# Embedding lookup, pairwise field products and a two-layer sigmoid MLP

A Trainium2 kernel in raw Bass, and a series of changes to it. Each change is traced through the code, then its result is given.

The pool engine gathers embedding rows into `z` for eight tiles of 128 samples; the tensor engine transposes them into PSUM, and the scalar and vector engines split them into `x_hi` and `x_lo`. Weights arrive through `sync`, are split the same way, and 116 turns of matmuls accumulate the first layer in PSUM banks. Pair products go from `pair_u` and `pair_v` through PSUM into `gram`, are transposed into `square`, added into `tail`, and transposed again as further input slices. The vector engine applies the ReLU and the second-layer weights, and the scalar engine ends with a sigmoid. `PLAN` assigns each `J`, `T`, `O`, `G`, `R` and `X` step to a unit, the tensor, scalar and vector queues follow that order, and semaphore counts such as `transposed`, `x_lo_done` and `gram_act` order the engines.

## The inputs

The reference program's inputs, by name, type and shape:

~~~text
r_x_dense: float32 [1024, 13]
r_x_sparse: int32 [1024, 26]
L0_rec_emb_tables: float32 [26, 6250, 64]
L0_rec_w1: float32 [2002, 2002]
L0_rec_b1: float32 [2002]
L0_rec_w2: float32 [2002, 1]
L0_rec_b2: float32 [1]
~~~

## The kernel

This version passes the check below.

~~~python
import concourse.bass as bass
from concourse import mybir
from contextlib import ExitStack
def product_interaction_mlp_kernel(nc, x_dense, x_sparse, emb, w1, b1, w2, b2, out):
    fp32 = mybir.dt.float32
    f32r = mybir.dt.float32r
    i32 = mybir.dt.int32
    ALU = mybir.AluOpType
    ACT = mybir.ActivationFunctionType
    AX = mybir.AxisListType
    P = 128
    BATCH, DENSE = x_dense.shape
    FIELDS, VOCAB, K = emb.shape
    HID = w1.shape[0]
    TILES = BATCH // P
    GROUP = 2
    PAIRS = FIELDS * (FIELDS - 1) // 2
    FP = FIELDS // 2
    TAIL = PAIRS + DENSE + 1
    TT = -(-TAIL // P)
    KT = FP + TT
    FIRST_PAIRS = (TT - 1) * P - DENSE - 1
    FULL = (TT - 1) * P
    HEAD = 64
    REST = PAIRS - FIRST_PAIRS - HEAD
    LOW_X = HEAD + REST
    LOW_W = slice(96, 96 + REST)
    SECOND = HEAD + 3 * REST
    PAIR_ROWS = HID - PAIRS
    HALVES = 2
    CW = [502, 500]
    HW = sum(CW)
    HSTEP = HID - HW
    CHUNKS = 4
    COL = [h * HSTEP + o for h in range(HALVES) for o in (0, CW[0])]
    WIDTH = CW * HALVES
    WIDE = 3
    EARLY_PAIRS = 2
    JOINT = [[((0,), 0, 1), ((1,), 0, 1)] + [((0, 1), k, 1) for k in range(1, FP)],
             [((2, 3), k, min(2, FP - k)) for k in range(0, FP, 2)]]
    RUNS = [[(1, [0], [0]), (0, [0], [0]), (1, [0], [1]), (0, [0], [1])]]
    RUNS += [[(1, [k], [0, 1]), (0, [k], [0, 1])] for k in (1, 2, 3)]
    RUNS += [[(0, [k], [0, 1]), (1, [k], [0, 1]), (1, [k + 1], [0, 1]), (0, [k + 1], [0, 1])] for k in (4, 6, 8)]
    RUNS += [[(0, [10], [0, 1]), (1, [10], [0, 1]), (1, [11, 12], [0, 1]), (0, [11, 12], [0, 1])]]
    CLOSE = 2
    BATCHES = [(0, 3), (3, 4), (7, 4), (11, FP - 11)]
    PARTS_OF = [(0, 7), (7, FP - 7)]
    QUAD = 32
    SIDES = 4
    APART = P // SIDES
    GB = 8
    GBANKS = APART // GB
    WARM_UP = 36
    XS = 4
    LEAD = 4
    TAIL_AFTER = {(1, 0, 9): [(0, 1)], (1, 0, 10): [(0, 0)], (2, 0, 4): [(1, 0)]}
    TURN, PIECES_OF, BATCH_OF = [], [], {}
    def add_turn(pair, h, ks, kind, tiles=None, pieces_of=None):
        TURN.append((ks, [3, 2] if h and pair == 0 else [2 * h, 2 * h + 1],
                     [GROUP * pair + b for b in (range(GROUP) if tiles is None else tiles)], kind))
        PIECES_OF.append(len(TURN) - 1 if pieces_of is None else pieces_of)
    for q, turns in enumerate(RUNS):
        for h, ks, tiles in turns:
            BATCH_OF[len(TURN)] = q
            add_turn(0, h, ks, "Z", tiles, len(TURN) - 2 if q == 0 and tiles == [1] else None)
    for pair in range(1, TILES // GROUP):
        for h in range(HALVES):
            split = pair == 1 and h == 0
            last = FP if split else KT
            for ks in [[k] for k in range(last - CLOSE)] + [list(range(last - CLOSE, last))]:
                add_turn(pair, h, ks, "Z" if split else "F")
                for tail_of in TAIL_AFTER.get((pair, h, ks[-1]), []):
                    add_turn(tail_of[0], tail_of[1], list(range(FP, KT)), "E")
    TURNS = len(TURN)
    PIECE = [(u, k) for u in range(TURNS) if PIECES_OF[u] == u for k in TURN[u][0]]
    PIECES = len(PIECE)
    FIRST_PIECE = [PIECE.index((PIECES_OF[u], TURN[u][0][0])) for u in range(TURNS)]
    FREE_AFTER = [max(v for v in range(TURNS) if PIECES_OF[v] == u) + 1 for u, _ in PIECE]
    LOADS = [(m, i) for m in range(PIECES) for i in range(2 if PIECE[m][1] == KT - 1 else 1)]
    FIRST_LOAD = [LOADS.index((m, 0)) for m in range(PIECES)] + [len(LOADS)]
    def sum_in(u, t, c):
        kind = TURN[u][3]
        if kind == "Z" and c == WIDE:
            return ("C", t, BATCH_OF[u])
        return (kind, t, c)
    def sums_of(u):
        _, cs, tiles, kind = TURN[u]
        return [sum_in(u, t, c) for c in cs for t in tiles]
    LAST_OF, FIRST_OF = {}, {}
    for u in range(TURNS):
        for s in sums_of(u):
            LAST_OF[s] = u
            FIRST_OF.setdefault(s, u)
    CLOSED = [s for u in range(TURNS) for s in sums_of(u) if LAST_OF[s] == u]
    SUMS = [s for s in CLOSED if s[0] in "EF"]
    ZSUMS = [s for s in CLOSED if s[0] == "Z" or s[0] == "C" and s[2] == 0]
    ADDED = [s for s in CLOSED if s[0] == "E" or s[0] == "C" and s[2] > 0]
    SIGNALLED = [s for s in CLOSED if s != sums_of(LAST_OF[s])[-1]]
    def kept(t, c):
        return GROUP * c + t % GROUP
    PLAN = {
        ('J', 0): [-1.0, 1.0, 2.1, 5.1, 6.1, 8.9, 10.6, 13.1, 14.6, 17.1, 18.7, 20.1, 20.7, 22.2],
        ('J', 1): [25.4, 25.8, 28.6, 29.9, 33.1, 35.0, 36.0],
        ('O', 0): [16.7, 24.3],
        ('G', 0): [24.9, 25.6, 25.8, 26.5],
        ('R', 0): [29.3],
        ('X', 0): [30.4],
        ('O', 1): [26.9, 27.7],
        ('G', 1): [30.4, 31.6, 31.7, 32.5],
        ('R', 1): [33.4],
        ('X', 1): [35.0],
        ('O', 2): [37.4, 38.8],
        ('G', 2): [41.1, 41.3, 41.9, 42.7],
        ('R', 2): [47.2],
        ('X', 2): [50.3],
        ('O', 3): [42.0, 45.9],
        ('G', 3): [48.3, 48.9, 49.5, 49.6],
        ('R', 3): [49.7],
        ('X', 3): [52.2],
        ('T', 4): [51.4, 52.2, 52.3, 54.7],
        ('O', 4): [52.3, 54.8],
        ('G', 4): [56.4, 57.0, 57.7, 59.7],
        ('R', 4): [62.0],
        ('X', 4): [64.8],
        ('T', 5): [51.7, 54.7, 55.1, 55.6],
        ('O', 5): [60.8, 61.4],
        ('G', 5): [64.3, 64.6, 64.7, 65.7],
        ('R', 5): [65.7],
        ('X', 5): [67.4],
        ('T', 6): [76.8, 78.2, 82.8, 84.6],
        ('O', 6): [85.1, 85.4],
        ('G', 6): [88.4, 88.4, 88.6, 88.7],
        ('R', 6): [88.9],
        ('X', 6): [93.5],
        ('T', 7): [70.6, 76.4, 76.5, 80.6],
        ('O', 7): [90.6, 90.9],
        ('G', 7): [94.3, 95.0, 95.5, 95.6],
        ('R', 7): [96.0],
        ('X', 7): [97.2],
    }
    WARM = []
    KINDS = "JTOGRXW"
    plan = [(int(10 * u + 0.5), KINDS.index(kind), t, q, kind)
            for (kind, t), places in PLAN.items() for q, u in enumerate(places)]
    plan += [(int(10 * u + 0.5), KINDS.index("W"), i, n, "W") for i, (u, n) in enumerate(WARM)]
    EARLY, LATE, WITHIN = {}, {}, {}
    for u, _, t, q, kind in sorted(plan):
        (EARLY if u % 10 < 5 else LATE).setdefault(u // 10, []).append((kind, t, q))
        if u % 10 >= 8:
            WITHIN.setdefault(u // 10 + 1, []).append((kind, t, q))
    FIRST = -1
    ORDER = [e for u in range(FIRST, TURNS) for e in EARLY.get(u, []) + LATE.get(u, [])]
    UNIT = {e: u for u in range(FIRST, TURNS) for e in EARLY.get(u, []) + LATE.get(u, [])}
    def count(kinds, event):
        return sum(e[0] in kinds for e in ORDER[:ORDER.index(event) + 1])
    def between(u):
        return [e for e in EARLY.get(u, []) + LATE.get(u, []) if e not in WITHIN.get(u + 1, [])]
    BANKS = 8
    SEATS = [[] for _ in range(BANKS)]
    SEAT = {}
    def sit(who, b):
        for n in (b, b + 1) if who[0] == "G" else (b,):
            SEATS[n].append(who)
        SEAT[who] = b
    wide_turns = len(BATCH_OF)
    seen = {}
    for u in range(FIRST, TURNS):
        sides = [6, 7] if u < wide_turns else [4, 5, 6, 7]
        here = [s for s in sums_of(u) if FIRST_OF[s] == u] if u >= 0 else []
        for who in here + WITHIN.get(u, []) + between(u):
            kind, t, c = who
            if kind in "OR":
                continue
            if kind == "Z":
                b = GROUP * c + t % GROUP
            elif kind == "F":
                b = GROUP * (c % 2) + t % GROUP
            elif kind == "G":
                b = min(sides[::2], key=lambda n: max(seen.get(n, n - BANKS), seen.get(n + 1, n + 1 - BANKS)))
                seen[b + 1] = len(SEAT) + 1
            else:
                b = min(sides, key=lambda n: seen.get(n, n - BANKS))
            sit(who, b)
            seen[b] = len(SEAT)
    def seated_before(who):
        out = []
        for seats in SEATS:
            n = seats.index(who) if who in seats else 0
            if n and seats[n - 1] not in out:
                out.append(seats[n - 1])
        return out
    def slices_of(event):
        kind, t, q = event
        if kind == "J":
            tiles, first, n = JOINT[t][q]
            return [(b, k) for b in tiles for k in range(first, first + n)]
        first, n = BATCHES[q]
        return [(t, k) for k in range(first, first + n)]
    def slices_event(t, k):
        if t < GROUP * EARLY_PAIRS:
            return next(("J", t // GROUP, q) for q, (tiles, first, n) in enumerate(JOINT[t // GROUP])
                        if t in tiles and first <= k < first + n)
        return next(("T", t, q) for q, (first, n) in enumerate(BATCHES) if first <= k < first + n)
    def placed(q, s):
        quad = (APART * s + GB * q) // QUAD
        m0 = GB * q % QUAD
        return slice(QUAD * quad, QUAD * (quad + 1)), slice(m0, m0 + GB)
    SPL = 6
    RAW = 4
    def turns_before(m):
        return FREE_AFTER[m - SPL] if m >= SPL else 0
    def by_act(t):
        return (0, 1, 2, 3)
    def act_banks(t, q):
        return sum(len(by_act(b)) for b in range(t)) + sum(g <= q for g in by_act(t))
    def dve_banks(t, q):
        return GBANKS * t + q + 1 - act_banks(t, q)
    two = "p a s f b -> p f (a s) b"
    sorted_rows = "p (a s b) -> p s a b"
    emb_rows = emb.rearrange("f v k -> (f v) k")
    def row_of(i):
        return sum(FIELDS - 1 - m for m in range(i))
    with ExitStack() as ctx:
        def sb(name, shape, dt):
            return ctx.enter_context(nc.sbuf_tensor(name, shape, dt))
        def sem(name):
            return ctx.enter_context(nc.semaphore(name))
        idx = sb("idx", [P, TILES, FIELDS], i32)
        ident = sb("ident", [P, P], fp32)
        dense = sb("dense", [P, TILES, DENSE], fp32)
        w2b = sb("w2b", [P, HALVES, HW], fp32)
        b2b = sb("b2b", [TILES, 1], fp32)
        z = sb("z", [P, 2, FIELDS * K], fp32)
        x_hi = sb("x_hi", [P, XS, KT, P], f32r)
        x_lo = sb("x_lo", [P, XS, KT, P], f32r)
        pair_u = sb("pair_u", [P, APART // 2, SIDES, QUAD, 2], f32r)
        pair_v = sb("pair_v", [P, APART // 2, SIDES, QUAD, 2], f32r)
        gram = sb("gram", [P, QUAD, FIELDS], fp32)
        square = sb("square", [P, FIELDS, QUAD], fp32)
        wrap = gram[:].bitcast(i32).rearrange("p (t m) f -> p t (m f)", t=QUAD)[:, 0:TILES, :]
        base = square[:].bitcast(i32).rearrange("p f m -> p (f m)").rearrange("p (t f) -> p t f", f=FIELDS)[:, 0:TILES, :]
        tail = sb("tail", [P, (TT + 1) * P], fp32)
        tail_head = tail[:, FULL:FULL + 3 * HEAD].rearrange("p (c h) -> p c h", c=3)
        tail_rest = tail[:, FULL + 3 * HEAD:FULL + 3 * HEAD + 3 * REST].rearrange("p (c r) -> p c r", c=3)
        w_raw = sb("w_raw", [P, RAW, HW], fp32)
        w_hi = sb("w_hi", [P, SPL, HW], f32r)
        w_lo = sb("w_lo", [P, SPL, HW], f32r)
        zpart = sb("zpart", [P, GROUP * CHUNKS, CW[0]], fp32)
        weighed = sb("weighed", [P, CW[0]], mybir.dt.bfloat16)
        parts = sb("parts", [P, TILES * CHUNKS], fp32)
        logits = sb("logits", [P, TILES], fp32)
        y = sb("y", [TILES, P], fp32)
        early = sb("early", [P, 1], fp32)
        ps = ctx.enter_context(nc.psum_tensor("ps", [P, BANKS, 512], fp32))
        idx_in = sem("idx_in")
        idx_rest = sem("idx_rest")
        dense_in = sem("dense_in")
        w2_in = sem("w2_in")
        b2_in = sem("b2_in")
        w_in = [sem(f"w_in{j}") for j in range(RAW)]
        base_done = sem("base_done")
        ident_zero = sem("ident_zero")
        ident_done = sem("ident_done")
        idx_step = sem("idx_step")
        idx_done = sem("idx_done")
        w2_zero = sem("w2_zero")
        gathered_j = [[sem(f"gathered_j{p}_{q}") for q in range(len(JOINT[p]))] for p in range(EARLY_PAIRS)]
        gathered = [[sem(f"gathered{z}_{q}") for q in range(len(BATCHES))] for z in range(2)]
        transposed = sem("transposed")
        x_hi_done = sem("x_hi_done")
        x_lo_done = sem("x_lo_done")
        pairs_act = sem("pairs_act")
        pairs_dve = sem("pairs_dve")
        gram_made = sem("gram_made")
        gram_act = sem("gram_act")
        gram_dve = sem("gram_dve")
        pad_zero = sem("pad_zero")
        turned = sem("turned")
        tail_done = sem("tail_done")
        w_hi_done = sem("w_hi_done")
        w_lo_done = sem("w_lo_done")
        w_used = sem("w_used")
        sum_made = sem("sum_made")
        zpart_done = sem("zpart_done")
        added = sem("added")
        weighed_done = sem("weighed_done")
        sum_done = sem("sum_done")
        y_made = sem("y_made")
        y_done = sem("y_done")
        out_done = sem("out_done")
        block = ctx.enter_context(nc.Block())
        def ahead(u):
            return [m for m in range(2, PIECES) if max(PIECE[m][0] - LEAD, turns_before(m) - 1, 0) == u]
        def bank(event):
            return ps[:, SEAT[event], :]
        def transfers(n):
            m, i = LOADS[n]
            return {FP: 4, KT - 1: 7 if i else 2}.get(PIECE[m][1], 1)
        def wanted(t, q, s):
            b = SEAT[("G", t, q)]
            of = ps[QUAD * s:QUAD * (s + 1), b:b + 2, :].rearrange("p n (m c) -> p (n m) c", c=P)
            of = of[:, :, QUAD * s:QUAD * (s + 1)].rearrange("p m (r k) -> p m r k", r=2)
            rows, at = placed(q, s)
            return gram[rows, at, :].rearrange("p m (k r) -> p m r k", r=2), of[:, :, :, 0:FP]
        def raw_count(m):
            return 16 * sum(transfers(i) for i in range(m % RAW, m + 1, RAW))
        def raw(n):
            return w_raw[0:SECOND if LOADS[n][1] else P, n % RAW, :]
        def high_of(n):
            m, i = LOADS[n]
            return w_lo[0:SECOND, m % SPL, :] if i else w_hi[:, m % SPL, :]
        def sum_ended(engine, s):
            if s in SIGNALLED:
                engine.wait_ge(sum_made, SIGNALLED.index(s) + 1)
            else:
                engine.wait_ge(w_used, LAST_OF[s] + 1)
        @block.sync
        def _(sp):
            by_tile = x_sparse.rearrange("(t p) f -> p t f", p=P)
            sp.dma_start(idx[:, 0:GROUP, :], by_tile[:, 0:GROUP, :]).then_inc(idx_in, 16)
            def load(n):
                (m, i), slot = LOADS[n], n % RAW
                u, k = PIECE[m]
                lo = min(COL[c] for c in TURN[u][1])
                cols = slice(lo, lo + HW)
                if n >= RAW:
                    sp.wait_ge(w_lo_done, n - RAW + 1)
                def put(at, first, count):
                    sp.dma_start(w_raw[at:at + count, slot, :], w1[first:first + count, cols]).then_inc(w_in[slot], 16)
                if k < FP:
                    put(0, DENSE + P * k, P)
                elif k == FP:
                    put(0, 0, DENSE)
                    sp.dma_start(w_raw[DENSE:DENSE + 1, slot, :], b1[cols].unsqueeze(0)).then_inc(w_in[slot], 16)
                    n = P - DENSE - 1
                    put(DENSE + 1, PAIR_ROWS, n // 16 * 16)
                    put(DENSE + 1 + n // 16 * 16, PAIR_ROWS + n // 16 * 16, n % 16)
                elif k < KT - 1:
                    put(0, PAIR_ROWS + P * (k - FP) - DENSE - 1, P)
                else:
                    put(0, PAIR_ROWS + FIRST_PAIRS, HEAD)
                    if i == 0:
                        put(HEAD, PAIR_ROWS + FIRST_PAIRS, HEAD)
                    else:
                        for c in range(3):
                            at = HEAD + REST * c
                            put(at, HID - REST, 16)
                            put(at + 16, HID - REST + 16, REST - 16)
            load(0)
            sp.dma_start(idx[:, GROUP:TILES, :], by_tile[:, GROUP:TILES, :]).then_inc(idx_rest, 16)
            for n in range(1, 6):
                load(n)
            for n in range(6, len(LOADS)):
                if n == 26:
                    sp.wait_ge(w2_zero, 1)
                    for h in range(HALVES):
                        o = 2 if h else 0
                        sp.dma_start(w2b[:, h, o:HW],
                                     w2[h * HSTEP + o:h * HSTEP + HW, :].rearrange("n o -> o n")
                                     .broadcast_to([P, HW - o])).then_inc(w2_in, 16)
                    sp.dma_start(b2b[:], b2.unsqueeze(0).broadcast_to([TILES, 1])).then_inc(b2_in, 16)
                if n == 14:
                    for b in range(2):
                        for s in range(SIDES):
                            sp.dma_start(dense[APART * s + b:APART * (s + 1):2, :, :],
                                         x_dense.rearrange("(t a s b) d -> s b a t d", a=APART // 2, s=SIDES, b=2)[s, b]
                                         ).then_inc(dense_in, 16)
                load(n)
            sp.wait_ge(y_done, 1)
            sp.dma_start(out.rearrange("(t p) o -> t (p o)", p=P), y[:]).then_inc(out_done, 16)
            sp.wait_ge(out_done, 16)
        @block.gpsimd
        def _(pool):
            nc.gpsimd.iota(base[:], pattern=[[0, TILES], [VOCAB, FIELDS]], base=0,
                           channel_multiplier=0).then_inc(base_done, 1)
            nc.gpsimd.memset(ident[:], 0.0).then_inc(ident_zero, 1)
            pool.wait_ge(ident_zero, 1)
            nc.gpsimd.affine_select(out=ident[:], in_=ident[:], compare_op=ALU.not_equal, fill=1.0, base=0,
                                    pattern=[[-1, P]], channel_multiplier=1).then_inc(ident_done, 1)
            def gather(t, k, done):
                for f in (2 * k, 2 * k + 1):
                    pool.indirect_dma_start(
                        out=z[:, t % 2, K * f:K * (f + 1)], out_offset=None, in_=emb_rows,
                        in_offset=bass.IndirectOffsetOnAxis(ap=idx[:, t, f:f + 1], axis=0),
                    ).then_inc(done, 16)
            pool.wait_ge(idx_done, 1)
            for pair in range(EARLY_PAIRS):
                if pair == 1:
                    pool.wait_ge(idx_done, 2)
                for q, (tiles, first, n) in enumerate(JOINT[pair]):
                    if pair:
                        pool.wait_ge(transposed, count("JTX", slices_event(tiles[-1] - GROUP, first + n - 1)))
                    for k in range(first, first + n):
                        for t in tiles:
                            gather(t, k, gathered_j[pair][q])
            for t in range(GROUP * EARLY_PAIRS, TILES):
                for q, (first, n) in enumerate(BATCHES):
                    pool.wait_ge(transposed, count("JTX", slices_event(t - GROUP, first + n - 1)))
                    for k in range(first, first + n):
                        gather(t, k, gathered[t % 2][q])
        @block.tensor
        def _(pe):
            def bank_free(who):
                for before in seated_before(who):
                    kind, t, q = before
                    if kind == "G" and q in by_act(t):
                        pe.wait_ge(gram_act, act_banks(t, q))
                    elif kind == "G":
                        pe.wait_ge(gram_dve, dve_banks(t, q))
                    elif kind in "JTX":
                        pe.wait_ge(x_lo_done, count("JTX", before))
                    elif kind == "Z" or kind == "C" and q == 0:
                        pe.wait_ge(zpart_done, ZSUMS.index(before) + 1)
                    elif kind in "CE":
                        pe.wait_ge(added, ADDED.index(before) + 1)
                    elif kind == "F":
                        pe.wait_ge(weighed_done, SUMS.index(before) + 1)
            def keep_warm(t, n):
                bank_free(("W", t, n))
                for _ in range(n):
                    nc.tensor.matmul(bank(("W", t, n))[:, 0:P], ident[:], ident[:], start=True, stop=True)
            def transpose_z(event):
                kind, t, q = event
                slices = slices_of(event)
                if kind == "J":
                    pe.wait_ge(gathered_j[t][q], 16 * 2 * len(slices))
                else:
                    pe.wait_ge(gathered[t % 2][q], 16 * 2 * len(slices) * (t // GROUP - EARLY_PAIRS + 1))
                bank_free(event)
                for j, (b, k) in enumerate(slices):
                    last = nc.tensor.transpose(bank(event)[:, P * j:P * (j + 1)],
                                               z[:, b % 2, P * k:P * (k + 1)], ident[:])
                last.then_inc(transposed, 1)
            def pair_products(t, q):
                if q == 0:
                    if t == 0:
                        pe.wait_ge(pad_zero, 1)
                    pe.wait_ge(pairs_act, len(PARTS_OF) * (t + 1))
                    pe.wait_ge(pairs_dve, len(PARTS_OF) * (t + 1))
                bank_free(("G", t, q))
                for g in range(GB):
                    row, b = GB * q + g, SEAT[("G", t, q)] + g // 4
                    last = nc.tensor.matmul(
                        ps[:, b, P * (g % 4):P * (g % 4 + 1)],
                        pair_u[:, row // 2, :, :, row % 2].rearrange("p s f -> p (s f)"),
                        pair_v[:, row // 2, :, :, row % 2].rearrange("p s f -> p (s f)"), start=True, stop=True)
                last.then_inc(gram_made, 1)
            def transpose_tail(t):
                pe.wait_ge(tail_done, t + 1)
                bank_free(("X", t, 0))
                for j in range(TT + 1):
                    last = nc.tensor.transpose(bank(("X", t, 0))[:, P * j:P * (j + 1)].rearrange(sorted_rows, s=SIDES, b=2),
                                               tail[:, P * j:P * (j + 1)], ident[:])
                last.then_inc(transposed, 1)
            def multiply(m):
                ks, cs, tiles, kind = TURN[m]
                lo = min(COL[c] for c in cs)
                def wait_x(done, t, k):
                    if k < FP and k == slices_of(slices_event(t, k))[0][1]:
                        pe.wait_ge(done, count("JTX", slices_event(t, k)))
                    if k == FP:
                        pe.wait_ge(done, count("JTX", ("X", t, 0)))
                def into(c, t):
                    return ps[:, SEAT[sum_in(m, t, c)], 0:WIDTH[c]]
                def of_w(w, c, k):
                    slot, at = (FIRST_PIECE[m] + ks.index(k)) % SPL, COL[c] - lo
                    return w[0:SECOND if k == KT - 1 and w is w_lo else P, slot, at:at + WIDTH[c]]
                def high_parts(c, t, k):
                    s = sum_in(m, t, c)
                    first = FIRST_OF[s] == m and k == ks[0]
                    if first:
                        bank_free(s)
                    wait_x(x_hi_done, t, k)
                    hi = x_hi[:, t % XS, k, :]
                    nc.tensor.matmul(into(c, t), hi, of_w(w_hi, c, k), start=first, stop=False)
                    if k < KT - 1:
                        nc.tensor.matmul(into(c, t), hi, of_w(w_lo, c, k), start=False, stop=False)
                def low_part(c, t, k):
                    s = sum_in(m, t, c)
                    end = LAST_OF[s] == m and k == ks[-1]
                    wait_x(x_lo_done, t, k)
                    if k < KT - 1:
                        low, by = x_lo[:, t % XS, k, :], of_w(w_hi, c, k)
                    else:
                        low, by = x_lo[0:SECOND, t % XS, k, :], of_w(w_lo, c, k)
                    last = nc.tensor.matmul(into(c, t), low, by, start=False, stop=end)
                    if end and s in SIGNALLED:
                        last.then_inc(sum_made, 1)
                    return last
                pe.wait_ge(w_hi_done, FIRST_LOAD[FIRST_PIECE[m] + len(ks)])
                pe.wait_ge(w_lo_done, FIRST_LOAD[FIRST_PIECE[m] + len(ks)])
                if LAST_OF[sums_of(m)[0]] == m or LAST_OF[sums_of(m)[-1]] == m:
                    for c in cs:
                        for t in tiles:
                            for k in ks:
                                high_parts(c, t, k)
                                last = low_part(c, t, k)
                        if c == cs[0]:
                            work_within(m)
                else:
                    for c in cs:
                        for t in tiles:
                            high_parts(c, t, ks[0])
                    work_within(m)
                    for c in cs:
                        for t in tiles:
                            last = low_part(c, t, ks[0])
                last.then_inc(w_used, 1)
            PARTS = {"J": lambda t, q: transpose_z(("J", t, q)), "T": lambda t, q: transpose_z(("T", t, q)),
                     "G": pair_products, "R": lambda t, q: None,
                     "X": lambda t, _: transpose_tail(t), "O": lambda t, q: None, "W": keep_warm}
            def work_within(u):
                for kind, t, q in WITHIN.get(u, []):
                    PARTS[kind](t, q)
            pe.wait_ge(ident_done, 1)
            for _ in range(WARM_UP):
                nc.tensor.matmul(ps[:, BANKS - 1, 0:P], ident[:], ident[:], start=True, stop=True)
            for u in range(FIRST, TURNS):
                if u >= 0:
                    multiply(u)
                for kind, t, q in between(u):
                    PARTS[kind](t, q)
            pe.wait_ge(sum_done, 1)
            nc.tensor.transpose(ps[0:TILES, BANKS - 1, 0:P], logits[:], ident[:]).then_inc(y_made, 1)
        @block.scalar
        def _(act):
            def split_piece(m):
                if turns_before(m):
                    act.wait_ge(w_used, turns_before(m))
                for n in range(FIRST_LOAD[m], FIRST_LOAD[m + 1]):
                    act.wait_ge(w_in[n % RAW], raw_count(n))
                    nc.scalar.copy(high_of(n), raw(n)).then_inc(w_hi_done, 1)
            def high_z(event):
                kind, t, _ = event
                slices = slices_of(event)
                act.wait_ge(transposed, count("JTX", event))
                (t, k), n = slices[0], slices[-1][1] - slices[0][1] + 1
                b = len(slices) // n
                nc.scalar.copy(x_hi[:, t % XS:t % XS + b, k:k + n, :],
                               bank(event)[:, 0:b * n * P].rearrange("p (t k b) -> p t k b", t=b, b=P)
                               ).then_inc(x_hi_done, 1)
            def pair_operands(t, q):
                first, n = PARTS_OF[q]
                if q == 0 and t >= 1:
                    act.wait_ge(gram_made, GBANKS * t)
                act.wait_ge(x_hi_done, count("JTX", slices_event(t, first + n - 1)))
                for par in range(2):
                    high = x_hi[K * par:K * (par + 1), t % XS, first:first + n, :].rearrange(
                        "p f (g b) -> p f g b", b=2)
                    at = QUAD // 2 * par + first
                    last = nc.scalar.copy(pair_u[0:K, :, :, at:at + n, :].rearrange(two), high)
                last.then_inc(pairs_act, 1)
            def read_pairs(t, q):
                if q in by_act(t):
                    if q == by_act(t)[0] and t >= 1:
                        act.wait_ge(turned, t)
                    act.wait_ge(gram_made, GBANKS * t + q + 1)
                    for s in range(SIDES):
                        to, of = wanted(t, q, s)
                        last = nc.scalar.copy(to, of)
                    last.then_inc(gram_act, 1)
            def high_tail(t):
                act.wait_ge(transposed, count("JTX", ("X", t, 0)))
                nc.scalar.copy(x_hi[:, t % XS, FP:KT, :].rearrange("p k b -> p (k b)"),
                               bank(("X", t, 0))[:, 0:TT * P])
                nc.scalar.copy(x_lo[:, t % XS, KT - 1, :], bank(("X", t, 0))[:, TT * P:(TT + 1) * P]
                               ).then_inc(x_hi_done, 1)
            def keep_z_part(s):
                kind, t, c = s
                c = WIDE if kind == "C" else c
                sum_ended(act, s)
                if kind == "Z" and t >= GROUP:
                    act.wait_ge(weighed_done, SUMS.index(("E", t - GROUP, c)) + 1)
                nc.scalar.copy(zpart[:, kept(t, c), 0:WIDTH[c]], ps[:, SEAT[s], 0:WIDTH[c]]
                               ).then_inc(zpart_done, 1)
            PARTS = {"J": lambda t, q: high_z(("J", t, q)), "T": lambda t, q: high_z(("T", t, q)),
                     "O": pair_operands, "G": read_pairs, "R": lambda t, q: None,
                     "W": lambda t, q: None,
                     "X": lambda t, _: high_tail(t)}
            act.wait_ge(ident_done, 1)
            nc.scalar.activation(early[:], ident[:, 0:1], ACT.Sigmoid)
            for m in range(2):
                split_piece(m)
            for u in range(FIRST, TURNS):
                for s in ZSUMS:
                    if LAST_OF[s] == u:
                        keep_z_part(s)
                for kind, t, q in EARLY.get(u, []):
                    PARTS[kind](t, q)
                for m in ahead(u):
                    split_piece(m)
                for kind, t, q in LATE.get(u, []):
                    PARTS[kind](t, q)
            act.wait_ge(b2_in, 16)
            act.wait_ge(y_made, 1)
            nc.scalar.activation(y[:], ps[0:TILES, BANKS - 1, 0:P], ACT.Sigmoid, bias=b2b[:]).then_inc(y_done, 1)
        @block.vector
        def _(dve):
            def make_rows(tiles, loaded, step):
                dve.wait_ge(loaded, 16)
                i, w = idx[:, tiles, :], wrap[:, tiles, :]
                nc.vector.tensor_scalar(w, i, 0, VOCAB, ALU.is_lt, ALU.mult).then_inc(idx_step, 1)
                dve.wait_ge(idx_step, step + 1)
                nc.vector.tensor_tensor(i, i, w, ALU.add).then_inc(idx_step, 1)
                dve.wait_ge(idx_step, step + 2)
                nc.vector.tensor_scalar(i, i, VOCAB - 1, 0, ALU.min, ALU.max).then_inc(idx_step, 1)
                dve.wait_ge(idx_step, step + 3)
                dve.wait_ge(base_done, 1)
                nc.vector.tensor_tensor(i, i, base[:, tiles, :], ALU.add).then_inc(idx_done, 1)
            make_rows(slice(0, GROUP), idx_in, 0)
            nc.vector.memset(tail[:, FULL + P + SECOND:], 0.0)
            nc.vector.memset(tail[:, DENSE:DENSE + 1], 1.0)
            nc.vector.memset(w2b[:, 1, 0:2], 0.0).then_inc(w2_zero, 1)
            def split_piece(m):
                for n in range(FIRST_LOAD[m], FIRST_LOAD[m + 1]):
                    dve.wait_ge(w_hi_done, n + 1)
                    high, low = high_of(n), w_lo[:, m % SPL, :]
                    if PIECE[m][1] == KT - 1:
                        at = LOW_W if LOADS[n][1] else slice(HEAD, P)
                        high, low = high[at, :], high[at, :]
                    else:
                        at = slice(0, P)
                    nc.vector.tensor_tensor(low, raw(n)[at, :], high, ALU.subtract).then_inc(w_lo_done, 1)
            def low_z(event):
                kind, t, _ = event
                slices = slices_of(event)
                dve.wait_ge(x_hi_done, count("JTX", event))
                (t, k), n = slices[0], slices[-1][1] - slices[0][1] + 1
                b = len(slices) // n
                nc.vector.tensor_tensor(x_lo[:, t % XS:t % XS + b, k:k + n, :],
                                        bank(event)[:, 0:b * n * P].rearrange("p (t k b) -> p t k b", t=b, b=P),
                                        x_hi[:, t % XS:t % XS + b, k:k + n, :],
                                        ALU.subtract).then_inc(x_lo_done, 1)
            def pair_operands(t, q):
                first, n = PARTS_OF[q]
                if q == 0 and t >= 1:
                    dve.wait_ge(gram_made, GBANKS * t)
                dve.wait_ge(x_lo_done, count("JTX", slices_event(t, first + n - 1)))
                for par in range(2):
                    at = QUAD // 2 * par + first
                    nc.vector.tensor_scalar(
                        pair_v[0:K, :, :, at:at + n, :].rearrange("p a s f b -> p (a s) f b"),
                        x_hi[K * par:K * (par + 1), t % XS, first:first + n, :].rearrange(
                            "p f (g b) -> p g f b", b=2).bitcast(fp32), 0.5, None, ALU.mult)
                    for pairs, x in ((pair_u, x_lo), (pair_v, x_hi)):
                        last = nc.vector.tensor_copy(
                            pairs[K:2 * K, :, :, at:at + n, :].rearrange("p a s f b -> p (a s) f b"),
                            x[K * par:K * (par + 1), t % XS, first:first + n, :].rearrange(
                                "p f (g b) -> p g f b", b=2))
                last.then_inc(pairs_dve, 1)
            def read_pairs(t, q):
                if q not in by_act(t):
                    if t >= 1:
                        dve.wait_ge(turned, t)
                    dve.wait_ge(gram_made, GBANKS * t + q + 1)
                    for s in range(SIDES):
                        to, of = wanted(t, q, s)
                        last = nc.vector.tensor_copy(to, of)
                    last.then_inc(gram_dve, 1)
            def make_tail(t):
                if t == 0:
                    dve.wait_ge(dense_in, 16 * 2 * SIDES)
                dve.wait_ge(gram_act, act_banks(t, GBANKS - 1))
                if t >= 1:
                    dve.wait_ge(tail_done, t)
                nc.vector.transpose(square[:].rearrange("p j (k r) -> p j r k", r=2),
                                    gram[:].rearrange("p (r m) j -> p j r m", r=2)).then_inc(turned, 1)
                if t >= 1:
                    dve.wait_ge(transposed, count("JTX", ("X", t - 1, 0)))
                nc.vector.tensor_copy(tail[:, 0:DENSE], dense[:, t, :])
                dve.wait_ge(turned, t + 1)
                for i in range(FIELDS - 1):
                    for lo, hi in ((0, FIRST_PAIRS), (FIRST_PAIRS, PAIRS - REST), (PAIRS - REST, PAIRS)):
                        first, end = max(lo, row_of(i)), min(hi, row_of(i + 1))
                        if first >= end:
                            continue
                        j, n = i + 1 + first - row_of(i), end - first
                        right, below = square[:, i, j:j + n], square[:, j:j + n, i]
                        if lo == 0:
                            to = tail[:, DENSE + 1 + first:DENSE + 1 + end]
                        else:
                            right = right.unsqueeze(1).broadcast_to([P, 3, n])
                            below = below.unsqueeze(1).broadcast_to([P, 3, n])
                            to = (tail_rest if hi == PAIRS else tail_head)[:, :, first - lo:end - lo]
                        last = nc.vector.tensor_tensor(to, right, below, ALU.add)
                last.then_inc(tail_done, 1)
            def low_tail(t):
                dve.wait_ge(x_hi_done, count("JTX", ("X", t, 0)))
                nc.vector.tensor_tensor(x_lo[:, t % XS, FP:KT - 1, :].rearrange("p k b -> p (k b)"),
                                        bank(("X", t, 0))[:, 0:FULL],
                                        x_hi[:, t % XS, FP:KT - 1, :].rearrange("p k b -> p (k b)"),
                                        ALU.subtract)
                last = x_lo[0:LOW_X, t % XS, KT - 1, :]
                nc.vector.tensor_tensor(last, bank(("X", t, 0))[0:LOW_X, TT * P:(TT + 1) * P], last,
                                        ALU.subtract).then_inc(x_lo_done, 1)
            def add_kept(s):
                kind, t, c = s
                c = WIDE if kind == "C" else c
                whole = zpart[:, kept(t, c), 0:WIDTH[c]]
                if kind == "C" and s[2] > 1 or kind == "E" and c == WIDE:
                    before = ("C", t, (s[2] if kind == "C" else len(RUNS)) - 1)
                    dve.wait_ge(added, ADDED.index(before) + 1)
                else:
                    dve.wait_ge(zpart_done, ZSUMS.index(("C", t, 0) if kind == "C" else ("Z", t, c)) + 1)
                sum_ended(dve, s)
                nc.vector.tensor_tensor(whole, ps[:, SEAT[s], 0:WIDTH[c]], whole, ALU.add).then_inc(added, 1)
                return whole
            def second_layer(s):
                kind, t, c = s
                n = SUMS.index(s)
                if n == 0:
                    dve.wait_ge(w2_in, 32)
                if kind == "E":
                    acc = add_kept(s)
                    dve.wait_ge(added, ADDED.index(s) + 1)
                else:
                    acc = ps[:, SEAT[s], 0:WIDTH[c]]
                    sum_ended(dve, s)
                if n:
                    dve.wait_ge(weighed_done, n)
                at = CW[0] * (c % 2)
                nc.vector.scalar_tensor_tensor(
                    out=weighed[:, 0:WIDTH[c]], in0=acc, scalar=0.0,
                    in1=w2b[:, c // 2, at:at + WIDTH[c]], op0=ALU.max, op1=ALU.mult,
                    accum_out=parts[:, CHUNKS * t + c:CHUNKS * t + c + 1]).then_inc(weighed_done, 1)
            PARTS = {"J": lambda t, q: low_z(("J", t, q)), "T": lambda t, q: low_z(("T", t, q)),
                     "O": pair_operands, "G": read_pairs, "R": lambda t, _: make_tail(t),
                     "W": lambda t, q: None,
                     "X": lambda t, _: low_tail(t)}
            split_piece(0)
            for pairs in (pair_u, pair_v):
                pads = pairs[:].bitcast(fp32).rearrange("p a s (r k) b -> p (a s) r (k b)", r=2)
                last = nc.vector.memset(pads[:, :, :, 2 * FP:], 0.0)
            last.then_inc(pad_zero, 1)
            split_piece(1)
            make_rows(slice(GROUP, TILES), idx_rest, 3)
            for u in range(FIRST, TURNS):
                for s in CLOSED:
                    if LAST_OF[s] == u and s in SUMS:
                        second_layer(s)
                    elif LAST_OF[s] == u and s in ADDED:
                        add_kept(s)
                for kind, t, q in EARLY.get(u, []):
                    PARTS[kind](t, q)
                for m in ahead(u):
                    split_piece(m)
                for kind, t, q in LATE.get(u, []):
                    PARTS[kind](t, q)
            dve.wait_ge(weighed_done, len(SUMS))
            nc.vector.tensor_reduce(out=logits[:], in_=parts[:].rearrange("p (t c) -> p t c", c=CHUNKS),
                                    axis=AX.X, op=ALU.add).then_inc(sum_done, 1)
_INS = ['r_x_dense', 'r_x_sparse', 'L0_rec_emb_tables', 'L0_rec_w1', 'L0_rec_b1', 'L0_rec_w2', 'L0_rec_b2']
_OUTS = [((1024, 1), 'float32')]
def kernel(**inputs):
    import numpy as _np
    import concourse.bacc as _bacc
    from concourse import mybir as _mybir
    from concourse.bass_utils import run_bass_kernel_spmd as _run
    nc = _bacc.Bacc("TRN2", target_bir_lowering=False, num_devices=1)
    arrays, args = {}, []
    for name in _INS:
        a = _np.ascontiguousarray(inputs[name])
        arrays[f"in_{name}_dram"] = a
        args.append(nc.dram_tensor(f"in_{name}_dram", a.shape, _mybir.dt.from_np(a.dtype), kind="ExternalInput").ap())
    for i, (shape, dtype) in enumerate(_OUTS):
        dt = _mybir.dt.from_np(_np.dtype(dtype))
        args.append(nc.dram_tensor(f"out_{i}_dram", shape, dt, kind="ExternalOutput").ap())
    product_interaction_mlp_kernel(nc, *args)
    r = _run(nc, [arrays], core_ids=[0])
    return r.results[0]["out_0_dram"]
~~~

## The check

Each version is built for the chip and then run in the instruction-level simulator with its race detector on. The run must end, and the outputs must be finite and agree with the reference within bounds. A version can fail by a data race (a PSUM bank conflict among them), a semaphore race, a deadlock, NaN or inf, wrong values, a read of memory that it has not written, or a refusal by the build. The simulator fills memory that was never written with NaN and refuses most reads of bytes that still belong to an earlier tile.

## Change 1, to the kernel above

~~~diff
--- before.py
+++ after.py
@@ -210,11 +210,12 @@
     def turns_before(m):
         return FREE_AFTER[m - SPL] if m >= SPL else 0
     def by_act(t):
-        return (0, 1, 2, 3)
+        return (0, 1, 2) if t < 4 else (0, 2)
     def act_banks(t, q):
         return sum(len(by_act(b)) for b in range(t)) + sum(g <= q for g in by_act(t))
     def dve_banks(t, q):
         return GBANKS * t + q + 1 - act_banks(t, q)
+    ACT_COPIES = (0, 1, 2, 3)
     two = "p a s f b -> p f (a s) b"
     sorted_rows = "p (a s b) -> p s a b"
     emb_rows = emb.rearrange("f v k -> (f v) k")
@@ -548,7 +549,11 @@
                     high = x_hi[K * par:K * (par + 1), t % XS, first:first + n, :].rearrange(
                         "p f (g b) -> p f g b", b=2)
                     at = QUAD // 2 * par + first
-                    last = nc.scalar.copy(pair_u[0:K, :, :, at:at + n, :].rearrange(two), high)
+                    nc.scalar.copy(pair_u[0:K, :, :, at:at + n, :].rearrange(two), high)
+                    if t in ACT_COPIES:
+                        nc.scalar.copy(pair_v[K:2 * K, :, :, at:at + n, :].rearrange(two), high)
+                    last = nc.scalar.mul(pair_v[0:K, :, :, at:at + n, :].rearrange(two),
+                                         high.bitcast(fp32), 0.5)
                 last.then_inc(pairs_act, 1)
             def read_pairs(t, q):
                 if q in by_act(t):
@@ -638,11 +643,7 @@
                 dve.wait_ge(x_lo_done, count("JTX", slices_event(t, first + n - 1)))
                 for par in range(2):
                     at = QUAD // 2 * par + first
-                    nc.vector.tensor_scalar(
-                        pair_v[0:K, :, :, at:at + n, :].rearrange("p a s f b -> p (a s) f b"),
-                        x_hi[K * par:K * (par + 1), t % XS, first:first + n, :].rearrange(
-                            "p f (g b) -> p g f b", b=2).bitcast(fp32), 0.5, None, ALU.mult)
-                    for pairs, x in ((pair_u, x_lo), (pair_v, x_hi)):
+                    for pairs, x in ((pair_u, x_lo), (pair_v, x_hi))[0:1 if t in ACT_COPIES else 2]:
                         last = nc.vector.tensor_copy(
                             pairs[K:2 * K, :, :, at:at + n, :].rearrange("p a s f b -> p (a s) f b"),
                             x[K * par:K * (par + 1), t % XS, first:first + n, :].rearrange(
@@ -661,8 +662,7 @@
                 if t == 0:
                     dve.wait_ge(dense_in, 16 * 2 * SIDES)
                 dve.wait_ge(gram_act, act_banks(t, GBANKS - 1))
-                if t >= 1:
-                    dve.wait_ge(tail_done, t)
+                dve.wait_ge(gram_dve, dve_banks(t, GBANKS - 1))
                 nc.vector.transpose(square[:].rearrange("p j (k r) -> p j r k", r=2),
                                     gram[:].rearrange("p (r m) j -> p j r m", r=2)).then_inc(turned, 1)
                 if t >= 1:
~~~

The change gives some `gram` bank reads to the vector engine, moves the halved `pair_v` write and some `pair_v` copies to the scalar engine, and replaces a `tail_done` wait in `make_tail` with a `gram_dve` wait. Two things are to be checked: whether `make_tail` rewrites `square` only after the previous tile's reads of it finish, and whether `pair_products` reads `pair_v` only after both engines' writes.

`make_tail` for tile t-1 reads `square` in its vector adds, and `make_tail` for tile t rewrites it. `by_act` leaves out group 3 for every tile, so `read_pairs(t, 3)` is always a vector step, and `PLAN` puts it between the two: ('R', 0) is 29.3, the last place of ('G', 1) 32.5, ('R', 1) 33.4. `dve_banks(t, GBANKS - 1)` is 1 to 4 for tiles 0 to 3, then 6, 8, 10, 12, reached only with that step's last copy. The Trainium skill's page on PSUM states that VectorE's queue is strict FIFO, so the count also covers the older adds and every vector write to `gram`.

On the scalar engine the `mul` with `par` 1 is issued last and carries `pairs_act`; the vector engine's last copy carries `pairs_dve`. `pair_products` waits for 2(t+1) of each. Rows `K:2 * K` of `pair_v` belong to the scalar engine for tiles 0 to 3 and to the vector engine afterwards, and from tile 1 both wait for `gram_made` at 4t before overwriting. Reads and writes are ordered.

Verdict: it passes the check.

Result: the version passed the check.

## Change 2, on top of change 1

~~~diff
--- before.py
+++ after.py
@@ -53,6 +53,8 @@
     WARM_UP = 36
     XS = 4
     LEAD = 4
+    AHEAD = 2.5
+    SPREAD = 0.6
     TAIL_AFTER = {(1, 0, 9): [(0, 1)], (1, 0, 10): [(0, 0)], (2, 0, 4): [(1, 0)]}
     TURN, PIECES_OF, BATCH_OF = [], [], {}
     def add_turn(pair, h, ks, kind, tiles=None, pieces_of=None):
@@ -201,6 +203,13 @@
             return next(("J", t // GROUP, q) for q, (tiles, first, n) in enumerate(JOINT[t // GROUP])
                         if t in tiles and first <= k < first + n)
         return next(("T", t, q) for q, (first, n) in enumerate(BATCHES) if first <= k < first + n)
+    GATHERS = [(b, f) for pair in range(EARLY_PAIRS) for tiles, first, n in JOINT[pair]
+               for k in range(first, first + n) for b in tiles for f in (2 * k, 2 * k + 1)]
+    GATHERS += [(t, f) for t in range(GROUP * EARLY_PAIRS, TILES) for f in range(FIELDS)]
+    GATE, due = {}, TURNS
+    for t, f in reversed(GATHERS):
+        due = min(due - SPREAD, UNIT[slices_event(t, f // 2)] - AHEAD)
+        GATE[(t, f)] = int(due)
     def placed(q, s):
         quad = (APART * s + GB * q) // QUAD
         m0 = GB * q % QUAD
@@ -252,6 +261,7 @@
         logits = sb("logits", [P, TILES], fp32)
         y = sb("y", [TILES, P], fp32)
         early = sb("early", [P, 1], fp32)
+        pause = sb("pause", [P, 1], fp32)
         ps = ctx.enter_context(nc.psum_tensor("ps", [P, BANKS, 512], fp32))
         idx_in = sem("idx_in")
         idx_rest = sem("idx_rest")
@@ -289,6 +299,7 @@
         y_made = sem("y_made")
         y_done = sem("y_done")
         out_done = sem("out_done")
+        paused = sem("paused")
         block = ctx.enter_context(nc.Block())
         def ahead(u):
             return [m for m in range(2, PIECES) if max(PIECE[m][0] - LEAD, turns_before(m) - 1, 0) == u]
@@ -380,10 +391,14 @@
                                     pattern=[[-1, P]], channel_multiplier=1).then_inc(ident_done, 1)
             def gather(t, k, done):
                 for f in (2 * k, 2 * k + 1):
+                    if GATE[(t, f)] > 0:
+                        pool.wait_ge(w_used, GATE[(t, f)])
                     pool.indirect_dma_start(
                         out=z[:, t % 2, K * f:K * (f + 1)], out_offset=None, in_=emb_rows,
                         in_offset=bass.IndirectOffsetOnAxis(ap=idx[:, t, f:f + 1], axis=0),
                     ).then_inc(done, 16)
+                    nc.gpsimd.memset(pause[:], 0.0).then_inc(paused, 1)
+                    pool.wait_ge(paused, GATHERS.index((t, f)) + 1)
             pool.wait_ge(idx_done, 1)
             for pair in range(EARLY_PAIRS):
                 if pair == 1:
~~~

The change holds each gather until `w_used` reaches a count from `GATE`, and follows each gather with a `pause` memset whose completion is awaited on `paused`. Two things are to be checked: whether no turn counted by a `GATE` value needs a gather that is still held, and whether the `paused` target taken from `GATHERS.index` matches the order in which `gather` is called.

`due` runs backwards over 208 gathers, and the `min` keeps each value at least 2.5 below the unit of its own event and of every later gather's event. The last gather, (7, 25), belongs to ('T', 7) at 80.6, unit 80, so its `GATE` is 77 and counts turns 0 to 76. Tiles 6 and 7 are first multiplied in turn 86. Tiles 4 and 5 have gates up to 44 and start in turn 55; tiles 2 and 3 have gates up to 13 and start in turn 26; tiles 0 and 1 come out negative and skip the wait. The tensor, scalar and vector queues follow `PLAN` by unit, so each has its work for the counted turns queued ahead of the held event.

`GATHERS` nests pair, `JOINT` entry, k, tile and field, exactly as the pool's loops do around `gather`. For tiles 4 to 7, `BATCHES` runs k from 0 to 12, so f runs 0 to 25. Transfer number n, counted from 1, therefore raises `paused` to n and awaits n. Only this memset raises `paused`, and the wait stands before the next one, so no target is ambiguous.

Verdict: it passes the check.

Result: the version passed the check.

## Change 3, on top of change 2

~~~diff
--- before.py
+++ after.py
@@ -261,7 +261,6 @@
         logits = sb("logits", [P, TILES], fp32)
         y = sb("y", [TILES, P], fp32)
         early = sb("early", [P, 1], fp32)
-        pause = sb("pause", [P, 1], fp32)
         ps = ctx.enter_context(nc.psum_tensor("ps", [P, BANKS, 512], fp32))
         idx_in = sem("idx_in")
         idx_rest = sem("idx_rest")
@@ -299,7 +298,6 @@
         y_made = sem("y_made")
         y_done = sem("y_done")
         out_done = sem("out_done")
-        paused = sem("paused")
         block = ctx.enter_context(nc.Block())
         def ahead(u):
             return [m for m in range(2, PIECES) if max(PIECE[m][0] - LEAD, turns_before(m) - 1, 0) == u]
@@ -389,16 +387,26 @@
             pool.wait_ge(ident_zero, 1)
             nc.gpsimd.affine_select(out=ident[:], in_=ident[:], compare_op=ALU.not_equal, fill=1.0, base=0,
                                     pattern=[[-1, P]], channel_multiplier=1).then_inc(ident_done, 1)
+            def landed(n):
+                t, f = GATHERS[n]
+                event = slices_event(t, f // 2)
+                if t < GROUP * EARLY_PAIRS:
+                    done, earlier = gathered_j[event[1]][event[2]], 0
+                else:
+                    done, earlier = gathered[t % 2][event[2]], 2 * BATCHES[event[2]][1] * (t // GROUP - EARLY_PAIRS)
+                mine = sum(1 for b, g in GATHERS[:n + 1] if slices_event(b, g // 2) == event)
+                pool.wait_ge(done, 16 * (earlier + mine))
             def gather(t, k, done):
                 for f in (2 * k, 2 * k + 1):
+                    n = GATHERS.index((t, f))
                     if GATE[(t, f)] > 0:
                         pool.wait_ge(w_used, GATE[(t, f)])
+                    if n and n % 4 == 0:
+                        landed(n - 1)
                     pool.indirect_dma_start(
                         out=z[:, t % 2, K * f:K * (f + 1)], out_offset=None, in_=emb_rows,
                         in_offset=bass.IndirectOffsetOnAxis(ap=idx[:, t, f:f + 1], axis=0),
                     ).then_inc(done, 16)
-                    nc.gpsimd.memset(pause[:], 0.0).then_inc(paused, 1)
-                    pool.wait_ge(paused, GATHERS.index((t, f)) + 1)
             pool.wait_ge(idx_done, 1)
             for pair in range(EARLY_PAIRS):
                 if pair == 1:
~~~

The change removes the `pause` memsets and instead makes every fourth gather wait, through `landed`, for the gather before it. Two things are to be checked: whether the count that `landed` awaits equals what the gathers issued so far add to that semaphore, and whether the `GATE` and `landed` waits never hold back a gather that a turn they depend on needs.

`landed(n - 1)` runs before gather n is issued. For tiles 0 to 3 each `JOINT` entry has its own semaphore, and `mine` counts the gathers of that entry so far: at n = 4 it is both gathers of `JOINT[0][1]`, 32; at n = 56 it is four of the eight in `JOINT[1][0]`, 64. From tile 4 on, tiles of equal parity share `gathered`. At n = 160 the gather before is (6, 3): `earlier` is 6 from tile 4, `mine` is 4, and the target 160 is all ten gathers times 16. Each target is the whole issued total, so no other transfer can meet it early.

A `landed` wait names transfers already issued, and these need no turn to finish. `GATE` is at most 77 for tiles 6 and 7, which turn 86 first reads; at most 44 for tiles 4 and 5, first read in turn 55; at most 13 for tiles 2 and 3, first read in turn 26; and negative for tiles 0 and 1. The turns counted by a gate read only earlier tiles, and the `min` keeps each gate below the unit of the transpose that awaits the gather, so both waits end.

Verdict: it passes the check.

Result: the version passed the check.

## Change 4, on top of change 2

~~~diff
--- before.py
+++ after.py
@@ -101,44 +101,44 @@
     def kept(t, c):
         return GROUP * c + t % GROUP
     PLAN = {
-        ('J', 0): [-1.0, 1.0, 2.1, 5.1, 6.1, 8.9, 10.6, 13.1, 14.6, 17.1, 18.7, 20.1, 20.7, 22.2],
-        ('J', 1): [25.4, 25.8, 28.6, 29.9, 33.1, 35.0, 36.0],
-        ('O', 0): [16.7, 24.3],
-        ('G', 0): [24.9, 25.6, 25.8, 26.5],
-        ('R', 0): [29.3],
-        ('X', 0): [30.4],
-        ('O', 1): [26.9, 27.7],
-        ('G', 1): [30.4, 31.6, 31.7, 32.5],
+        ('J', 0): [-0.8, 1.0, 2.1, 5.1, 6.1, 8.9, 10.6, 13.1, 14.6, 17.1, 18.6, 20.1, 20.9, 22.4],
+        ('J', 1): [25.3, 25.8, 28.6, 29.9, 33.1, 35.0, 37.4],
+        ('O', 0): [15.5, 23.8],
+        ('G', 0): [24.7, 24.9, 25.5, 26.2],
+        ('R', 0): [28.3],
+        ('X', 0): [33.4],
+        ('O', 1): [28.1, 29.8],
+        ('G', 1): [31.6, 31.7, 31.7, 32.5],
         ('R', 1): [33.4],
-        ('X', 1): [35.0],
-        ('O', 2): [37.4, 38.8],
-        ('G', 2): [41.1, 41.3, 41.9, 42.7],
-        ('R', 2): [47.2],
-        ('X', 2): [50.3],
-        ('O', 3): [42.0, 45.9],
-        ('G', 3): [48.3, 48.9, 49.5, 49.6],
-        ('R', 3): [49.7],
+        ('X', 1): [35.2],
+        ('O', 2): [35.8, 38.3],
+        ('G', 2): [40.4, 41.0, 41.2, 42.5],
+        ('R', 2): [44.8],
+        ('X', 2): [50.7],
+        ('O', 3): [44.7, 45.2],
+        ('G', 3): [48.2, 48.3, 49.5, 49.6],
+        ('R', 3): [50.3],
         ('X', 3): [52.2],
-        ('T', 4): [51.4, 52.2, 52.3, 54.7],
-        ('O', 4): [52.3, 54.8],
-        ('G', 4): [56.4, 57.0, 57.7, 59.7],
-        ('R', 4): [62.0],
-        ('X', 4): [64.8],
-        ('T', 5): [51.7, 54.7, 55.1, 55.6],
-        ('O', 5): [60.8, 61.4],
-        ('G', 5): [64.3, 64.6, 64.7, 65.7],
-        ('R', 5): [65.7],
-        ('X', 5): [67.4],
-        ('T', 6): [76.8, 78.2, 82.8, 84.6],
-        ('O', 6): [85.1, 85.4],
-        ('G', 6): [88.4, 88.4, 88.6, 88.7],
-        ('R', 6): [88.9],
+        ('T', 4): [51.2, 51.6, 52.8, 54.2],
+        ('O', 4): [53.8, 54.8],
+        ('G', 4): [56.1, 56.3, 56.8, 56.9],
+        ('R', 4): [58.3],
+        ('X', 4): [66.5],
+        ('T', 5): [53.5, 54.0, 54.1, 56.0],
+        ('O', 5): [60.1, 60.5],
+        ('G', 5): [63.9, 64.4, 64.5, 65.5],
+        ('R', 5): [65.9],
+        ('X', 5): [67.2],
+        ('T', 6): [77.4, 77.9, 81.6, 82.0],
+        ('O', 6): [86.3, 87.2],
+        ('G', 6): [88.7, 88.7, 88.8, 89.1],
+        ('R', 6): [90.5],
         ('X', 6): [93.5],
-        ('T', 7): [70.6, 76.4, 76.5, 80.6],
-        ('O', 7): [90.6, 90.9],
-        ('G', 7): [94.3, 95.0, 95.5, 95.6],
-        ('R', 7): [96.0],
-        ('X', 7): [97.2],
+        ('T', 7): [73.6, 73.8, 77.5, 80.1],
+        ('O', 7): [91.0, 92.4],
+        ('G', 7): [94.7, 95.4, 95.7, 95.7],
+        ('R', 7): [96.4],
+        ('X', 7): [97.5],
     }
     WARM = []
     KINDS = "JTOGRXW"
@@ -397,8 +397,6 @@
                         out=z[:, t % 2, K * f:K * (f + 1)], out_offset=None, in_=emb_rows,
                         in_offset=bass.IndirectOffsetOnAxis(ap=idx[:, t, f:f + 1], axis=0),
                     ).then_inc(done, 16)
-                    nc.gpsimd.memset(pause[:], 0.0).then_inc(paused, 1)
-                    pool.wait_ge(paused, GATHERS.index((t, f)) + 1)
             pool.wait_ge(idx_done, 1)
             for pair in range(EARLY_PAIRS):
                 if pair == 1:
~~~

The change gives `PLAN` new places for many events and removes the `pause` memset and `paused` wait after each gather. Two things are to be checked: whether `GATE`, recomputed from the new places, never awaits a `w_used` count that needs a held gather, and whether `transpose_tail` can raise `transposed` while a `make_tail` ordered ahead of it on the vector engine waits for that count.

With the new places the last gather, (7, 25), still has its event in unit 80, so its `GATE` is 77, and tiles 6 and 7 are first multiplied in turn 86. Stepping back by `SPREAD` gives at most 45 for tiles 4 and 5, which start in turn 55, and at most 14 for tiles 2 and 3, which start in turn 26. Tiles 0 and 1 get negative values. No counted turn reads a held tile, and the `min` keeps each gate below the unit of the transpose that awaits the gather. The removed memset guarded no data.

('R', 1) and ('X', 0) share 33.4, and `KINDS` sorts R first; ('R', 3) at 50.3 precedes ('X', 2) at 50.7, and ('R', 5) at 65.9 precedes ('X', 4) at 66.5. The awaited `transpose_tail` needs `tail_done` from `make_tail` in units 28, 44 and 58, all earlier. Its banks are 7, 4 and 6, last held by ('G', 1, 2), ('G', 3, 2) and ('G', 5, 2). Group 2 is read by the scalar engine, so `bank_free` awaits `gram_act` at 6, 12 and 16. Turn 66 has its one piece split in unit 62. Nothing behind the waiting `make_tail` is needed.

Verdict: it passes the check.

Result: the version passed the check.

## Change 5, on top of change 2

~~~diff
--- before.py
+++ after.py
@@ -101,44 +101,44 @@
     def kept(t, c):
         return GROUP * c + t % GROUP
     PLAN = {
-        ('J', 0): [-1.0, 1.0, 2.1, 5.1, 6.1, 8.9, 10.6, 13.1, 14.6, 17.1, 18.7, 20.1, 20.7, 22.2],
-        ('J', 1): [25.4, 25.8, 28.6, 29.9, 33.1, 35.0, 36.0],
-        ('O', 0): [16.7, 24.3],
-        ('G', 0): [24.9, 25.6, 25.8, 26.5],
-        ('R', 0): [29.3],
-        ('X', 0): [30.4],
-        ('O', 1): [26.9, 27.7],
-        ('G', 1): [30.4, 31.6, 31.7, 32.5],
+        ('J', 0): [-0.8, 1.0, 2.1, 5.1, 6.1, 8.9, 10.6, 13.1, 14.6, 17.1, 18.6, 20.1, 20.9, 22.4],
+        ('J', 1): [25.3, 25.8, 28.6, 29.9, 33.1, 35.0, 37.4],
+        ('O', 0): [15.5, 23.8],
+        ('G', 0): [24.7, 24.9, 25.5, 26.2],
+        ('R', 0): [28.3],
+        ('X', 0): [33.4],
+        ('O', 1): [28.1, 29.8],
+        ('G', 1): [31.6, 31.7, 31.7, 32.5],
         ('R', 1): [33.4],
-        ('X', 1): [35.0],
-        ('O', 2): [37.4, 38.8],
-        ('G', 2): [41.1, 41.3, 41.9, 42.7],
-        ('R', 2): [47.2],
-        ('X', 2): [50.3],
-        ('O', 3): [42.0, 45.9],
-        ('G', 3): [48.3, 48.9, 49.5, 49.6],
-        ('R', 3): [49.7],
+        ('X', 1): [35.2],
+        ('O', 2): [35.8, 38.3],
+        ('G', 2): [40.4, 41.0, 41.2, 42.5],
+        ('R', 2): [44.8],
+        ('X', 2): [50.7],
+        ('O', 3): [44.7, 45.2],
+        ('G', 3): [48.2, 48.3, 49.5, 49.6],
+        ('R', 3): [50.3],
         ('X', 3): [52.2],
-        ('T', 4): [51.4, 52.2, 52.3, 54.7],
-        ('O', 4): [52.3, 54.8],
-        ('G', 4): [56.4, 57.0, 57.7, 59.7],
-        ('R', 4): [62.0],
-        ('X', 4): [64.8],
-        ('T', 5): [51.7, 54.7, 55.1, 55.6],
-        ('O', 5): [60.8, 61.4],
-        ('G', 5): [64.3, 64.6, 64.7, 65.7],
-        ('R', 5): [65.7],
-        ('X', 5): [67.4],
-        ('T', 6): [76.8, 78.2, 82.8, 84.6],
-        ('O', 6): [85.1, 85.4],
-        ('G', 6): [88.4, 88.4, 88.6, 88.7],
-        ('R', 6): [88.9],
+        ('T', 4): [51.2, 51.6, 52.8, 54.2],
+        ('O', 4): [53.8, 54.8],
+        ('G', 4): [56.1, 56.3, 56.8, 56.9],
+        ('R', 4): [58.3],
+        ('X', 4): [66.5],
+        ('T', 5): [53.5, 54.0, 54.1, 56.0],
+        ('O', 5): [60.1, 60.5],
+        ('G', 5): [63.9, 64.4, 64.5, 65.5],
+        ('R', 5): [65.9],
+        ('X', 5): [67.2],
+        ('T', 6): [77.4, 77.9, 81.6, 82.0],
+        ('O', 6): [86.3, 87.2],
+        ('G', 6): [88.7, 88.7, 88.8, 89.1],
+        ('R', 6): [90.5],
         ('X', 6): [93.5],
-        ('T', 7): [70.6, 76.4, 76.5, 80.6],
-        ('O', 7): [90.6, 90.9],
-        ('G', 7): [94.3, 95.0, 95.5, 95.6],
-        ('R', 7): [96.0],
-        ('X', 7): [97.2],
+        ('T', 7): [73.6, 73.8, 77.5, 80.1],
+        ('O', 7): [91.0, 92.4],
+        ('G', 7): [94.7, 95.4, 95.7, 95.7],
+        ('R', 7): [96.4],
+        ('X', 7): [97.5],
     }
     WARM = []
     KINDS = "JTOGRXW"
@@ -261,7 +261,6 @@
         logits = sb("logits", [P, TILES], fp32)
         y = sb("y", [TILES, P], fp32)
         early = sb("early", [P, 1], fp32)
-        pause = sb("pause", [P, 1], fp32)
         ps = ctx.enter_context(nc.psum_tensor("ps", [P, BANKS, 512], fp32))
         idx_in = sem("idx_in")
         idx_rest = sem("idx_rest")
@@ -299,7 +298,6 @@
         y_made = sem("y_made")
         y_done = sem("y_done")
         out_done = sem("out_done")
-        paused = sem("paused")
         block = ctx.enter_context(nc.Block())
         def ahead(u):
             return [m for m in range(2, PIECES) if max(PIECE[m][0] - LEAD, turns_before(m) - 1, 0) == u]
@@ -389,16 +387,26 @@
             pool.wait_ge(ident_zero, 1)
             nc.gpsimd.affine_select(out=ident[:], in_=ident[:], compare_op=ALU.not_equal, fill=1.0, base=0,
                                     pattern=[[-1, P]], channel_multiplier=1).then_inc(ident_done, 1)
+            def landed(n):
+                t, f = GATHERS[n]
+                event = slices_event(t, f // 2)
+                if t < GROUP * EARLY_PAIRS:
+                    done, earlier = gathered_j[event[1]][event[2]], 0
+                else:
+                    done, earlier = gathered[t % 2][event[2]], 2 * BATCHES[event[2]][1] * (t // GROUP - EARLY_PAIRS)
+                mine = sum(1 for b, g in GATHERS[:n + 1] if slices_event(b, g // 2) == event)
+                pool.wait_ge(done, 16 * (earlier + mine))
             def gather(t, k, done):
                 for f in (2 * k, 2 * k + 1):
+                    n = GATHERS.index((t, f))
                     if GATE[(t, f)] > 0:
                         pool.wait_ge(w_used, GATE[(t, f)])
+                    if n >= 2:
+                        landed(n - 2)
                     pool.indirect_dma_start(
                         out=z[:, t % 2, K * f:K * (f + 1)], out_offset=None, in_=emb_rows,
                         in_offset=bass.IndirectOffsetOnAxis(ap=idx[:, t, f:f + 1], axis=0),
                     ).then_inc(done, 16)
-                    nc.gpsimd.memset(pause[:], 0.0).then_inc(paused, 1)
-                    pool.wait_ge(paused, GATHERS.index((t, f)) + 1)
             pool.wait_ge(idx_done, 1)
             for pair in range(EARLY_PAIRS):
                 if pair == 1:
~~~

The change gives `PLAN` new places and replaces the `pause` memsets with a `landed` wait on the gather two earlier. Two things are to be checked: whether each `make_tail` can obtain its `transposed` count where its event precedes the previous tile's `X`, and whether the count `landed` awaits identifies that gather's completion while the next gather may be incrementing the same semaphore.

`PLAN` puts ('R', 1) ahead of ('X', 0) at 33.4, ('R', 3) at 50.3 ahead of ('X', 2), and ('R', 5) at 65.9 ahead of ('X', 4). The awaited `transpose_tail` needs `tail_done` from `make_tail` in units 28, 44 and 58, and its bank was last held by group 2 of tile 1, 3 or 5, which the scalar engine reads. No vector step behind the waiting `make_tail` is needed, so these counts arrive.

`JOINT[0][0]` is `((0,), 0, 1)`, so gathers 0 and 1 both add 16 to `gathered_j[0][0]`. The third transfer has n = 2 and runs `landed(0)`: `earlier` is 0, `mine` is 1, and the pool waits for 16. Gather 1 is already issued, and the Trainium skill's page on DMA bandwidth and descriptors states that two transfers in flight on one semaphore can fill such a count between them. The value does not identify gather 0. A chip would not be harmed, because `transpose_z` waits for the full 32 before reading `z`; the semaphore race is against the check's rule.

Verdict: it fails with a semaphore race.

Result: the version failed with a semaphore race.

~~~text
SemaphoreRace: Pool (I-434) waits for semaphore $115 gathered_j0_0 >= 16, which can be met by Pool (I-428) (incremented it to 16) and also by Pool (I-431) (incremented it to 32): on hardware the wait may pass after either.
~~~

## Change 6, to the kernel above

~~~diff
--- before.py
+++ after.py
@@ -210,7 +210,7 @@
     def turns_before(m):
         return FREE_AFTER[m - SPL] if m >= SPL else 0
     def by_act(t):
-        return (0, 1, 2, 3)
+        return (0, 1, 2) if t < 4 else (0, 2)
     def act_banks(t, q):
         return sum(len(by_act(b)) for b in range(t)) + sum(g <= q for g in by_act(t))
     def dve_banks(t, q):
~~~

The change alters `by_act` so that the vector engine reads one of each tile's four `gram` bank groups for the first four tiles and two thereafter. Two things are to be checked: whether `bank_free` awaits the `gram_act` or `gram_dve` count that the actual reader of each bank raises, and whether every write to `gram` has completed before `make_tail` transposes it.

`bank_free` asks `q in by_act(t)` and awaits `gram_act` at `act_banks(t, q)`, or else `gram_dve` at `dve_banks(t, q)`. `read_pairs` makes the same test on each engine before raising its count. For tile 0, group 3 that is `gram_dve` at 1; for tile 4, group 1 it is 18 - 13 = 5, after four vector reads from the earlier tiles. Every bank awaits its actual reader.

For tile 0 the vector engine now copies group 3 into rows 24 to 31 of `gram`, raising `gram_dve`. `make_tail(0)` then waits for `dense_in` and for `gram_act` at 3, which covers groups 0 to 2 only, and its `nc.vector.transpose` reads all 32 rows. No wait in `make_tail` names `gram_dve`. From tile 1 the `tail_done` wait covers the previous tile's adds, which are queued before this tile's copy. The Trainium skill's page on VectorE states that queue order does not make a same-engine read after write safe. For tile 5 the last group and ('R', 5) both sit at 65.7, so the transpose directly follows the copies. The transpose races with the vector write of `gram`.

Verdict: it fails with a data race.

Result: the version failed with a data race.

~~~text
RaceCondition: Single-core race (core 0)
READ(gram) without proper synchronization with prior op WRITE(gram) which is DVE instruction #87, but this READ is only synchronized with DVE instructions through #85.
Prior Instruction I-4822 : DVE TensorCopy wait:S[gram_made]>=4 out=[dt.float32@gram_set+624:[[832, 32], [26, 8], [1, 2], [2, 13]]] in=[dt.float32@ps_set+2048:[[4096, 32], [128, 8], [16, 2], [1, 13]]] 
Current Instruction I-4849 : DVE StreamTranspose wait:S[gram_act]>=3 out=[dt.float32@square_set:[[832, 128], [32, 26], [1, 2], [2, 16]]] in=[dt.float32@gram_set:[[832, 128], [1, 26], [26, 32]]]  update:S[turned]++1
~~~
